# A change to a kernel

A Trainium2 kernel in Tile for eight cores. Each change is traced through the code before it is run; then its result is given, and at the end why.

## The inputs

From the reference program:

~~~python
kernel_name = 'mk_adj_resnorm_d1_adj_r2_d9d0b1'
_drawn_inputs = setup_float32
def setup_float32(seed: int=0):
    np.random.seed(seed)
    _w = jnp.asarray
    def _rec_inputs():
        import jax
        import jax.numpy as jnp
        _gk = jax.random.key(0)
        x = -0.0005207 + 1.001 * jax.random.normal(jax.random.fold_in(_gk, 1), (8192, 128), jnp.float32)
        _a = jax.random.bernoulli(jax.random.fold_in(_gk, 2), 0.000488281, (8192, 8192))
        _a = jnp.logical_or(_a, jnp.swapaxes(_a, -1, -2))
        _a = jnp.logical_or(_a, jnp.eye(8192, dtype=bool))
        _af = _a.astype(jnp.float32)
        adj = _af
        return (x, adj)
    x, adj = _rec_inputs()
    def _L0_gnn_setup():
        import jax, jax.numpy as jnp
        import numpy as np
        NEG_INF = -9000000000000000.0
        NEG_SLOPE = 0.2
        key = jax.random.key(0)
        k1, k2, k3, k4 = jax.random.split(key, 4)
        N, d_in, d_out = (4096, 128, 128)
        x = jax.random.normal(k1, (N, d_in), dtype=jnp.float32)
        adj = jax.random.randint(k2, (N, N), 0, 2).astype(jnp.float32)
        W = jax.random.normal(k3, (d_in, d_out), dtype=jnp.float32) * (1.0 / np.sqrt(d_in))
        a = jax.random.normal(k4, (2 * d_out,), dtype=jnp.float32) * (1.0 / np.sqrt(2 * d_out))
        return {'x': x, 'adj': adj, 'W': W, 'a': a}
    _L0_gnn_all = _L0_gnn_setup()
    _L0_gnn_in = {k: v for k, v in _L0_gnn_all.items() if k in ('W', 'a')}
    del _L0_gnn_all
    return {'x': x, 'adj': adj, 'L0_gnn_W': _L0_gnn_in['W'], 'L0_gnn_a': _L0_gnn_in['a']}
def setup_float32(seed=0):
    import zlib
    import numpy as np
    out = dict(_drawn_inputs(seed))
    spreads = {}
    factors = {}
    for name, (base, spread) in spreads.items():
        noise = np.random.default_rng([zlib.crc32(name.encode()), seed]).standard_normal(out[name].shape)
        drawn = base * np.exp(spread * noise) if base else spread * noise
        out[name] = jnp.asarray(drawn.astype(out[name].dtype))
    for name, factor in factors.items():
        out[name] = (out[name] * factor).astype(out[name].dtype)
    return out
def setup_inputs():
    return {k: jnp.asarray(v).astype(jnp.bfloat16) for k, v in setup_float32(0).items()}
~~~

## The kernel

This version passes the check below.

~~~python
from concourse import bass, mybir
from concourse.libnrt import PhysicalAddress, get_dma_mask_from_physical, logical_to_physical_core_id
BF = mybir.dt.bfloat16
F32 = mybir.dt.float32
Alu = mybir.AluOpType
Act = mybir.ActivationFunctionType
AX = mybir.AxisListType
ENG = mybir.EngineType
D = 128
R = 1024
RT = R // 128
U = 32
NP = 4
PC = 2
NO = RT // PC
LIM = 40.0
LOGK = -40.0
TCLIP = 100.0
SMIN = -LIM - 0.625
def input_shard_spec():
    return {"adj": (("core_a", "core_b", "hbm"), None), "x": (("core_a", "core_b", "hbm"), None)}
def kernel(tc, ins, outs):
    nc = tc.nc
    x, adj, W, a = ins["x"], ins["adj"], ins["L0_gnn_W"], ins["L0_gnn_a"]
    out = outs[0]
    SYNC = mybir.DependencyInfo(mybir.DependencyClass.Sync, mybir.DependencyReason.DATA)
    order, nb = [], 0
    for c in range(16):
        order.append((0, c))
        if c not in (9, 12):
            order.append((1, nb))
            nb += 1
    order += [(1, c) for c in range(nb, 16)]
    QPOS = 31
    POOL_UNITS = {0, 4, 6, 9, 11, 13, 17}
    PLAN = (
        "T0 G0 T1 S0 W1 T2 G1 P1 M1 W0 T3 W2 T4 W3 S4 M2 G2 T5 M3 W5 W4 M0 G3 T6 D0 T7 S6 M5 W7 V0 T8 G4 W6 "
        "M4 T9 W8 T10 S9 M7 G5 A0 T11 W9 W10 M6 S11 P2 G6 M8 M10 G7 A1 T12 W11 M9 W12 T13 G8 M12 S13 G9 T14 "
        "A2 T15 W13 M11 W14 T16 W15 M14 W16 T17 A3 M15 S17 G10 V1 P3 T18 M13 W18 W17 M16 G11 A4 M18 G12 T19 "
        "A5 T20 M17 W19 T21 W20 M19 W21 T22 M20 W22 M21 G13 T23 A6 T24 W23 T25 M22 W24 M23 W25 G14 M24 V2 T26 "
        "T27 W26 M25 A7 W27 M26 G15 T28 T29 M27 W28 W29 M28 E0 T30 T31 W30 Q0 M29 H0 W31 R0 "
    )
    NBUF = 13
    with (
        tc.sbuf_pool(name="const", bufs=1) as cp,
        tc.sbuf_pool(name="adjp", bufs=NBUF) as ap_,
        tc.sbuf_pool(name="work", bufs=3) as wp,
        tc.psum_pool(name="psum", bufs=1) as pp,
        tc.manual_schedule(),
    ):
        def const(name, shape, dtype=F32):
            return cp.tile(shape, dtype, name=name)
        x_own = const("x_own", [128, RT, D], BF)
        w_sb = const("w_sb", [128, D], BF)
        a_sb = const("a_sb", [128, 2, D], BF)
        ident = const("ident", [128, 128], BF)
        ident_f = const("ident_f", [128, 128])
        zero = const("zero", [128, 512], BF)
        eps = const("eps", [128, 1])
        ones = const("ones", [128, 1], BF)
        smin = const("smin", [128, 2])
        logk = const("logk", [128, 1])
        prod = const("prod", [128, 2, D])
        wa = const("wa", [128, 2])
        wa4 = const("wa4", [128, 4], BF)
        wlo = const("wlo", [128, 2])
        wsb = const("wsb", [128, 2, 128], BF)
        wmean = const("wmean", [128, 1])
        wc = const("wc", [128, D], BF)
        xT = [const(f"xT{al}", [128, 2, 64, 4], BF) for al in range(2)]
        xTn = [xT[n // 4][:].rearrange("d h q t -> d (h q t)")[:, n % 4 * 128:n % 4 * 128 + 128] for n in range(RT)]
        xTo = [xT[al][:].rearrange("d h q t -> d t (h q)") for al in range(2)]
        xw_own = [const(f"xw_own{k}", [128, 2, D], BF) for k in range(NP)]
        xw = const("xw", [128, NP, 8, 2, D], BF)
        c_own = const("c_own", [128, RT])
        bt = const("bt", [128, 8, 2, RT])
        b_col, tcol = bt[:, :, 0, :], bt[:, :, 1, :]
        bt_own = const("bt_own", [128, 2, RT])
        bo, t_own = bt_own[:, 0, :], bt_own[:, 1, :]
        s_own = const("s_own", [128, RT])
        ts0 = const("ts0", [128, RT, 4])
        rb = const("rb", [128, 2, 2, 256], BF)
        adjd = const("adjd", [128, RT], BF)
        ro = const("ro", [128, RT])
        wo = const("wo", [128, RT])
        nod = const("nod", [128, RT])
        dfix = const("dfix", [128, RT])
        dg = const("dg", [128, RT, 128], BF)
        rec = const("rec", [128, D + 1])
        every = const("every", [128, 8, RT, D], BF)
        y_all = const("y_all", [128, RT, D], BF)
        xc = const("xc", [128, RT, D])
        xs = const("xs", [128, RT])
        xm = const("xm", [128, RT])
        zs = const("zs", [128, RT, 2, 64])
        v = const("v", [128, RT, D])
        s_cl = [zs[:, 0:4].rearrange("p t h q -> p (t h q)"), v[:, 0:4].rearrange("p t d -> p (t d)")]
        vj = const("vj", [128, PC, D], BF)
        ss = const("ss", [128, RT])
        tclip = const("tclip", [128, RT])
        sq = const("sq", [128, 8, RT])
        okp = const("okp", [128, 1])
        okb = const("okb", [128, 1], BF)
        cnt = const("cnt", [1, 1], mybir.dt.int32)
        rstd = const("rstd", [128, RT])
        rs = const("rs", [128, RT])
        nc.sync.dma_start(out=x_own[:].rearrange("p (a t) d -> p a t d", a=2), in_=x[:, :].rearrange("(a p t) d -> p a t d", a=2, t=4))
        nc.scalar.dma_start(out=w_sb[:], in_=W[:, :])
        nc.sync.dma_start(out=a_sb[:], in_=a[:].rearrange("(o k d) -> o k d", o=1, k=2).to_broadcast([128, 2, D]))
        adj_v = adj[:, :].rearrange("(a p t) (r k j) -> p a t k r j", a=2, t=4, r=8, k=NP)
        adj_t = []
        def load_adj(after=None, part=None):
            u = len(adj_t) - (part == 1)
            if part != 1:
                adj_t.append(ap_.tile([128, 4, 2, 256], BF, name="at"))
            at = adj_t[u]
            al, c = order[u]
            k, r = c // 4, c % 4 * 2
            i = slice(0, 2) if part is None else slice(part, part + 1)
            ld = nc.sync.dma_start(out=at[:, :, i], in_=adj_v[:, al, :, k, r:r + 2, :][:, :, i])
            if after is not None:
                tc.add_manual_dep(ld.ins, after.ins.name, SYNC, reason="behind the exchange")
        for _ in range(2):
            load_adj()
        load_adj(part=0)
        pid = nc.sync.partition_id()
        nc.gpsimd.memset(ident[:], 1.0)
        nc.gpsimd.affine_select(out=ident[:], in_=ident[:], pattern=[[-1, 128]], compare_op=Alu.is_equal,
                                fill=0.0, base=0, channel_multiplier=1)
        nc.vector.memset(zero[:], 0.0)
        nc.vector.memset(logk[:], LOGK)
        nc.vector.memset(smin[:, 0:1], -SMIN)
        nc.vector.memset(smin[:, 1:2], LOGK - 0.8 * SMIN)
        nc.vector.memset(eps[:], 1e-5)
        nc.vector.memset(ones[:], 1.0)
        nc.vector.tensor_copy(ident_f[:], ident[:])
        y_every = nc.dram_tensor("y_every", [128, 8, RT * D], BF)
        ccm = tc.collective(replica_groups=[list(range(8))], shared_outs=[bt[:], xw[:], every[:], y_every[:]], sems=2 + NP + NO)
        cc = ccm.__enter__()
        PT = [pp.tile([128, 2, 1024], BF, name=f"pt{i}") for i in range(3)]
        def pt_bf(i):
            return PT[i % 3][:].rearrange("p h (e t q) -> p h e t q", e=4, t=4)
        def pt_f32(i):
            return PT[i % 3][:].bitcast(F32)
        zT = [pp.tile([128, 512], F32, name=f"zT{al}") for al in range(2)]
        sc = zT[1][:, 256:256 + RT * 4].rearrange("p (n k) -> p n k", k=4)
        for _ in range(6):
            nc.tensor.matmul(zT[1][:, :], zero[:, 0:128], zero[:], start=True, stop=True)
        nc.vector.tensor_tensor(prod[:], a_sb[:], w_sb[:].rearrange("p (o d) -> p o d", o=1).to_broadcast([128, 2, D]),
                                Alu.mult)
        nc.vector.tensor_reduce(out=wa[:], in_=prod[:], axis=AX.X, op=Alu.add)
        ptx = [PT[h][:].rearrange("p a (k r) -> p a k r", r=128) for h in range(2)]
        for h in range(2):
            for k in range(4):
                nc.tensor.transpose(ptx[h][:, 0, k, :], x_own[:, h * 4 + k, :], ident[:])
        nc.scalar.activation(vj[:, 0, :], w_sb[:], Act.Copy, accum_out=wmean[:])
        nc.vector.tensor_copy(xTo[0], ptx[0][:, 0, 0:4])
        nc.scalar.copy(xTo[1], ptx[1][:, 0, 0:4])
        nc.gpsimd.tensor_copy(wa4[:, 0:2], wa[:])
        nc.gpsimd.tensor_tensor(wlo[:], wa[:], wa4[:, 0:2], Alu.subtract)
        nc.gpsimd.tensor_copy(wa4[:, 2:4], wlo[:])
        nc.scalar.mul(wmean[:], wmean[:], -1.0 / D)
        nc.scalar.activation(wc[:], w_sb[:], Act.Identity, bias=wmean[:])
        for n in range(RT):
            nc.tensor.matmul(sc[:, n, :], xTn[n], wa4[:], start=True, stop=True)
        for k in range(2):
            nc.vector.tensor_scalar(wsb[:, k, :], zero[:, 0:128], wa4[:, 2 * k:2 * k + 1], None, Alu.add)
        nc.vector.tensor_copy(ts0[:], sc)
        t_inst = nc.vector.tensor_tensor(t_own, ts0[:, :, 1], ts0[:, :, 3], Alu.add)
        nc.vector.tensor_scalar(tclip[:], t_own, TCLIP, -TCLIP, Alu.min, Alu.max)
        nc.scalar.activation(bo, tclip[:], Act.Exp, bias=logk[:], scale=0.8)
        nc.scalar.activation(c_own[:], tclip[:], Act.Exp, scale=0.2)
        pw = pt_f32(0).rearrange("p a (n d) -> p a n d", d=D)
        sbc = [zT[0][:], pt_f32(2)[:, 0, :]]
        def pw_of(n):
            return zT[1][:, n * 128:(n + 1) * 128] if n < 2 else pw[:, n // 4, n % 4, :]
        def mm_xw(n):
            nc.tensor.matmul(pw_of(n), xTn[n], wc[:], start=True, stop=True)
        mm_xw(0)
        mm_xw(1)
        for al in range(2):
            for h in range(2):
                for k in range(2):
                    nc.tensor.matmul(sbc[al][:, h * 256:(h + 1) * 256], wsb[:, k, :],
                                     xT[al][:, h].rearrange("d q t -> d t q"),
                                     start=k == 0, stop=k == 1)
        for n in range(2, RT):
            mm_xw(n)
        def evac_xw(k, engine):
            c = c_own[:, 2 * k:2 * k + 2]
            if k == 1:
                pass
            elif engine is nc.vector:
                nc.vector.tensor_copy(xw_own[k][:, :, D - 1], c)
            else:
                nc.scalar.copy(xw_own[k][:, :, D - 1], c)
            for e in range(2):
                n = 2 * k + e
                src, dst = pw_of(n)[:, 0:D - 1], xw_own[k][:, e, 0:D - 1]
                if engine is nc.vector:
                    last = nc.vector.tensor_scalar(dst, src, c[:, e:e + 1], None, Alu.mult)
                else:
                    last = nc.scalar.activation(dst, src, Act.Copy, scale=c[:, e:e + 1])
            return last
        nc.scalar.activation(s_cl[0], sbc[0], Act.Relu, bias=smin[:, 0:1])
        e_inst = evac_xw(0, nc.vector)
        nc.vector.tensor_scalar(s_cl[1], sbc[1], SMIN, None, Alu.max)
        inc = cc.remote_dma_broadcast_einops(
            bt[:].rearrange("p r i n -> p r (i n)"), bt_own[:].rearrange("p i n -> p (i n)"), remote_sem=cc.sems[0],
            repeat="R p f -> S p R f")
        def send_xw(k):
            inc = cc.remote_dma_broadcast_einops(
                xw[:, k].rearrange("p r e d -> p r (e d)"), xw_own[k][:].rearrange("p n d -> p (n d)"),
                remote_sem=cc.sems[1 + k], repeat="R p f -> S p R f")
            cc.wait_inc(cc.sems[1 + k], inc, acquire=[xw[:, k]])
        send_xw(0)
        cc.wait_inc(cc.sems[0], inc, acquire=[bt[:]])
        for al in range(2):
            rba = rb[:, al].rearrange("p h f -> p (h f)")
            nc.scalar.activation(rba, s_cl[al], Act.Exp, bias=(smin[:, 1:2], logk[:])[al], scale=-0.8)
        for k in range(1, NP):
            evac_xw(k, nc.scalar)
        nc.gpsimd.tensor_copy(rec[:, 0:D - 1], ident_f[:, 0:D - 1])
        nc.gpsimd.tensor_scalar(rec[:, D - 1:D], ident_f[:, D - 1:D], 1.0, None, Alu.subtract)
        nc.gpsimd.tensor_copy(rec[:, D:D + 1], ident_f[:, D - 1:D])
        def scores():
            nc.vector.tensor_tensor(s_own[:], ts0[:, :, 0], ts0[:, :, 2], Alu.add)
            nc.vector.tensor_scalar(wo[:], s_own[:], SMIN, None, Alu.max)
        def diagonal():
            nc.vector.tensor_scalar(nod[:], adjd[:], 0.0, None, Alu.is_le)
            nc.vector.tensor_tensor(wo[:], bo, ro[:], Alu.max)
            nc.vector.tensor_tensor(dfix[:], wo[:], nod[:], Alu.mult)
        def in_range():
            nc.vector.tensor_tensor(sq[:], tcol, tcol, Alu.mult)
            nc.vector.tensor_scalar(sq[:], sq[:], LIM * LIM, None, Alu.is_le)
            nc.vector.tensor_reduce(out=okp[:], in_=sq[:], axis=AX.XY, op=Alu.min)
            nc.vector.tensor_copy(okb[:], okp[:])
        def diag_matrix(n):
            nc.scalar.activation(dg[:, n, :], ident[:], Act.Copy, scale=dfix[:, n:n + 1])
        def row_sum(t):
            nc.scalar.activation(xc[:, t, :], x_own[:, t, :], Act.Copy, accum_out=xs[:, t:t + 1])
        def center(t):
            nc.scalar.activation(xc[:, t, :], x_own[:, t, :], Act.Identity, bias=xm[:, t:t + 1])
        def scores_r():
            nc.scalar.activation(ro[:], wo[:], Act.Exp, bias=logk[:], scale=-0.8)
        def load_diagonal():
            nc.sync.dma_start(
                out=adjd[:], in_=adj[:, :].flatten()[bass.ds(pid * R, R, 8 * R + 1)].rearrange("(n p) -> p n", n=RT))
        jobs = {"D": [load_diagonal], "V": [scores, diagonal, in_range],
                "A": [lambda: [row_sum(t) for t in range(4)], lambda: [row_sum(t) for t in range(4, 8)],
                      lambda: [scores_r(), nc.scalar.mul(xm[:], xs[:], -1.0 / D)],
                      lambda: [center(t) for t in range(4)],
                      lambda: [diag_matrix(n) for n in range(4)], lambda: [diag_matrix(n) for n in range(4, 8)],
                      lambda: [center(t) for t in range(4, 8)],
                      lambda: nc.scalar.activation(rs[:, 0:1], eps[:], Act.Sqrt)]}
        pts, pTs, gts = {}, {}, {}
        def tile_of(c, e):
            return c // 4, c % 4 * 2 + e // 2, e % 2
        def slot(u):
            return u + 1 + (u > QPOS)
        def stage_tr(u):
            at = adj_t[u]
            pt = pt_bf(slot(u))
            for e in range(4):
                for t in range(4):
                    for h in range(2):
                        q = slice(h * 64, (h + 1) * 64)
                        nc.tensor.transpose(pt[:, h, e, t, :], at[q, t, e // 2, e % 2 * 128:e % 2 * 128 + 128], ident[q, q])
            pts[u] = pt
        def stage_g(c):
            gt = wp.tile([128, 2, 2, 4, 256], BF, name="gt", bufs=7)
            gts[c] = gt
            for e in range(4):
                k, r, e2 = tile_of(c, e)
                n = 2 * k + e2
                nc.vector.tensor_scalar(gt[:, :, :, e, :].rearrange("p a h f -> p (a h) f"),
                                        rb[:].rearrange("p a h f -> p (a h) f"), b_col[:, r, n:n + 1], None, Alu.max)
        avs = {}
        def stage_sign(u):
            avs[u] = wp.tile([128, 2048], BF, name="av", bufs=2)
            nc.scalar.activation(avs[u][:], pts[u].rearrange("p h e t q -> p (h e t q)"), Act.Sign)
        def stage_ew(u):
            al, c = order[u]
            if u == U - 1:
                pTs[u] = wp.tile([128, 2, 4, 256], BF, name="pT", bufs=7)
                for part in range(2):
                    f = lambda ap: ap.rearrange("p h e r -> p (h e) r")[:, :, part * 128:part * 128 + 128]
                    pt = pts[u].rearrange("p h e t q -> p (h e) (t q)")[:, :, part * 128:part * 128 + 128]
                    nc.vector.tensor_tensor(f(pTs[u][:]), pt, f(gts[c][:, al]), Alu.min)
                return
            pTs[u] = wp.tile([128, 2, 4, 256], BF, name="pT", bufs=7)
            g = gts[c][:, al].rearrange("p h e r -> p (h e r)")
            o = pTs[u][:].rearrange("p h e r -> p (h e r)")
            if u in POOL_UNITS:
                nc.gpsimd.tensor_tensor(o, avs[u][:], g, Alu.mult)
            else:
                nc.vector.tensor_tensor(o, pts[u].rearrange("p h e t q -> p (h e t q)"), g, Alu.min)
        done = [0, 0]
        def stage_mm(u, part=None):
            al, c = order[u]
            for e in range(4):
                k, r, e2 = tile_of(c, e)
                w, f = (256, 0) if part is None else (128, 256 * part)
                p = pTs[u][:, :, e, f // 2:f // 2 + w].rearrange("p h (t q) -> p t h q", q=64)
                nc.tensor.matmul(zT[al if part is None else part][:, f:f + 2 * w], xw[:, k, r, e2, :], p,
                                 start=(part == 0 and u == U - 2 or not done[al]) and e == 0,
                                 stop=(part is not None and u == U - 1 or done[al] == (15, 13)[al]) and e == 3,
                                 skip_group_check=part is not None)
            if part == 0:
                return
            done[al] += 1
            if done[al] == 13:
                for n in range(4 * al, 4 * al + 4):
                    h, q0 = n % 4 // 2, n % 2 * 32
                    z = zT[al][:].rearrange("d (t h q) -> d t h q", h=2, q=64)
                    nc.tensor.matmul(
                        z[:, :, h, q0:q0 + 32], xw_own[n // 2][:, n % 2, :], dg[:, n, :].rearrange("k (q t) -> k t q", t=4),
                        start=False, stop=False, skip_group_check=True)
        out_v = out[:, :].rearrange("(r a p t) d -> p a r t d", r=8, a=2, t=4)
        def project(t0, n, slot):
            ph = pt_f32(slot).rearrange("p a (b d) -> p (a b) d", d=1024 // n)
            for k in range(n):
                nc.tensor.matmul(ph[:, k, 0:D + 1], zs[:, t0 + k, :, :].rearrange("p h q -> p (h q)"), rec[:], start=True, stop=True)
            return ph
        def residual(t0, n, ph):
            nc.vector.reciprocal(rs[:, t0:t0 + n], ph[:, :, D])
            for k in range(n):
                t = t0 + k
                nc.vector.scalar_tensor_tensor(v[:, t, :], ph[:, k, 0:D], rs[:, t:t + 1], xc[:, t, :], Alu.mult, Alu.add)
                nc.scalar.activation(vj[:, k % PC, :], v[:, t, :], Act.Square, accum_out=ss[:, t:t + 1])
            ts_ = slice(t0, t0 + n)
            nc.scalar.activation(rstd[:, ts_], ss[:, ts_], Act.Sqrt, bias=eps[:], scale=1.0 / D)
        def finish(t0, n, engine):
            ts_ = slice(t0, t0 + n)
            nc.vector.reciprocal(rstd[:, ts_], rstd[:, ts_])
            for t in range(t0, t0 + n):
                engine.tensor_scalar(y_all[:, t, :], v[:, t, :], rstd[:, t:t + 1], None, Alu.mult)
        def to_rank0(cs):
            for arm in tc.SwitchCoreId([ENG.Pool, ENG.SP]):
                rank = arm.logical % 8
                first = arm.logical - rank
                node = arm.node_id_4
                dst = logical_to_physical_core_id(first, node)
                for c in cs:
                    ts_ = slice(c * PC, (c + 1) * PC)
                    al, t0 = c * PC // 4, c * PC % 4
                    sem = cc.sems[1 + NP + c]
                    if rank:
                        pa = PhysicalAddress.from_phys(dst, node_id=node)
                        cc.remote_dma(every[:, rank, ts_, :], y_all[:, ts_, :], remote_sem=sem, pid=pa.pnc, routing_id=pa.rid,
                                      dma_engine_mask=get_dma_mask_from_physical(int(arm) % 128, dst))
                    else:
                        inc = sum(bin(get_dma_mask_from_physical(logical_to_physical_core_id(first + r, node), dst)).count("1")
                                  for r in range(1, 8))
                        cc.wait_inc(sem, inc, acquire=[every[:, 1:8, ts_, :]])
                        nc.sync.dma_start(out=out_v[:, al, 0, t0:t0 + PC, :], in_=y_all[:, ts_, :])
                        nc.sync.dma_start(out=out_v[:, al, 1:8, t0:t0 + PC, :], in_=every[:, 1:8, ts_, :])
        load_adj(after=t_inst, part=1)
        def first_evac(_):
            nc.scalar.copy(zs[:, 0:4].rearrange("p t h q -> p (t h q)"), zT[0][:])
        def first_project(_):
            first.append(project(0, 4, QPOS + 2))
            cn = pt_f32(QPOS + 2)[0:1, 0, 200:201]
            nc.tensor.matmul(cn, okb[:], ones[:], start=True, stop=True)
            nc.vector.tensor_copy(cnt[:], cn)
        def first_residual(_):
            residual(0, 4, first[0])
        def second_evac(_):
            nc.scalar.copy(zs4, zT[1][:, 0:256])
        zs4 = zs[:, 4:6].rearrange("p t h q -> p (t h q)")
        first = []
        started = 0
        for op in PLAN.split():
            kind, i = op[0], int(op[1:])
            if kind == "T":
                stage_tr(i)
                for _ in range((2, 0, 4)[i] if i < 3 else 0):
                    nc.tensor.matmul(zT[1][:], zero[:, 0:128], zero[:], start=True, stop=True)
                started = i + 1
                while len(adj_t) < min(U, 8 if i < 2 else started + NBUF - 1):
                    load_adj()
            elif kind == "P":
                if i == 1:
                    nc.vector.tensor_copy(xw_own[1][:, :, D - 1], c_own[:, 2:4])
                send_xw(i)
            elif kind in jobs:
                jobs[kind][i]()
            else:
                {"G": stage_g, "S": stage_sign, "W": stage_ew, "M": stage_mm, "E": first_evac, "Q": first_project,
                 "R": first_residual, "H": second_evac}[kind](i)
        finish(0, 4, nc.gpsimd)
        to_rank0([0, 1])
        for u in (U - 2, U - 1):
            for part in range(2):
                stage_mm(u, part)
        nc.vector.tensor_tensor(zs4, zT[0][:, 0:256], zs4, Alu.add)
        nc.scalar.copy(zs[:, 6:8].rearrange("p t h q -> p (t h q)"), zT[1][:, 256:512])
        ph2 = project(4, 2, slot(U - 2))
        ph3 = project(6, 2, slot(U - 1))
        residual(4, 2, ph2)
        residual(6, 2, ph3)
        finish(4, 2, nc.vector)
        to_rank0([2])
        finish(6, 2, nc.vector)
        to_rank0([3])
        safe = nc.values_load(cnt[0:1, 0:1], min_val=0, max_val=128)
        with tc.If(safe < 128):
            def flat(dtype):
                at = ap_.tile([128, 4, 2, 256], BF, name="at")
                return at[:].rearrange("p t r c -> p (t r c)").bitcast(dtype)[:, 0:1024]
            small = const("small", [128, 16])
            mx = const("mx", [128, 8])
            t_row = nc.dram_tensor("t_row", [8 * R], F32)
            for r in range(8):
                nc.gpsimd.dma_start(out=t_row[r * R:(r + 1) * R].rearrange("(n p) -> p n", p=128), in_=tcol[:, r, :])
            def chunk(n, ch):
                at, tr, pen = flat(BF), flat(F32), flat(F32)
                nc.gpsimd.dma_start(out=at, in_=adj[n * 128:(n + 1) * 128, ch * R:(ch + 1) * R])
                nc.gpsimd.dma_start(out=tr, in_=t_row[ch * R:(ch + 1) * R].rearrange("(o c) -> o c", o=1).to_broadcast([128, R]))
                nc.vector.tensor_scalar(pen, at, 0.0, -1e30, Alu.is_le, Alu.mult)
                return tr, pen
            def lrelu(dst, src):
                nc.vector.scalar_tensor_tensor(dst, src, 0.2, src, Alu.mult, Alu.max)
            for n in range(RT):
                s, t = s_own[:, n:n + 1], t_own[:, n:n + 1]
                neg_m, wd, u0, u1 = (small[:, i:i + 1] for i in range(4))
                for ch in range(8):
                    tr, pen = chunk(n, ch)
                    nc.vector.tensor_tensor(pen, pen, tr, Alu.add)
                    nc.vector.tensor_reduce(out=mx[:, ch:ch + 1], in_=pen, axis=AX.X, op=Alu.max)
                nc.vector.tensor_reduce(out=u0, in_=mx[:], axis=AX.X, op=Alu.max)
                nc.vector.tensor_tensor(u0, u0, t, Alu.max)
                nc.vector.tensor_tensor(u0, u0, s, Alu.add)
                lrelu(u1, u0)
                nc.vector.tensor_scalar(neg_m, u1, -1.0, None, Alu.mult)
                zf = zT[0]
                for ch in range(8):
                    tr, pen = chunk(n, ch)
                    z, l, p = flat(F32), flat(F32), flat(BF)
                    nc.vector.tensor_scalar(z, tr, s, None, Alu.add)
                    lrelu(l, z)
                    nc.vector.tensor_scalar(z, tr, TCLIP, -TCLIP, Alu.min, Alu.max)
                    nc.vector.scalar_tensor_tensor(l, z, -0.2, l, Alu.mult, Alu.add)
                    nc.vector.tensor_tensor(l, l, pen, Alu.add)
                    nc.scalar.activation(p, l, Act.Exp, bias=neg_m)
                    pt = PT[ch % 3][:].rearrange("p a (i r) -> p a i r", r=128)
                    for i in range(RT):
                        nc.tensor.transpose(pt[:, 0, i, :], p[:, i * 128:(i + 1) * 128], ident[:])
                    pTf = flat(BF)
                    nc.vector.tensor_copy(pTf, pt[:, 0].rearrange("p i r -> p (i r)"))
                    for i in range(RT):
                        nc.tensor.matmul(zf[:, 0:D], pTf[:, i * 128:(i + 1) * 128], xw[:, i // 2, ch, i % 2, :],
                                         start=ch == 0 and i == 0, stop=False)
                nc.vector.tensor_tensor(u0, s, t, Alu.add)
                lrelu(u1, u0)
                nc.vector.scalar_tensor_tensor(u1, tclip[:, n:n + 1], -0.2, u1, Alu.mult, Alu.add)
                nc.scalar.activation(wd, u1, Act.Exp, bias=neg_m)
                nc.vector.tensor_tensor(wd, wd, nod[:, n:n + 1], Alu.mult)
                nc.vector.tensor_scalar(dg[:, n, :], ident[:], wd, None, Alu.mult)
                nc.tensor.matmul(zf[:, 0:D], dg[:, n, :], xw_own[n // 2][:, n % 2, :], start=False, stop=True)
                h, xr = flat(F32)[:, 0:D], flat(BF)[:, 0:D]
                nc.gpsimd.dma_start(out=xr, in_=x[n * 128:(n + 1) * 128, :])
                nc.vector.reciprocal(u0, zf[:, D - 1:D])
                nc.vector.tensor_scalar(h[:, 0:D - 1], zf[:, 0:D - 1], u0, None, Alu.mult)
                nc.vector.tensor_reduce(out=u1, in_=h[:, 0:D - 1], axis=AX.X, op=Alu.add)
                nc.vector.tensor_scalar(h[:, D - 1:D], u1, -1.0, None, Alu.mult)
                nc.vector.tensor_tensor(h, h, xr, Alu.add)
                nc.vector.tensor_reduce(out=u0, in_=h, axis=AX.X, op=Alu.add)
                nc.vector.tensor_scalar(u0, u0, -1.0 / D, None, Alu.mult)
                nc.vector.tensor_scalar(h, h, u0, None, Alu.add)
                sqh = flat(F32)[:, 0:D]
                nc.vector.tensor_tensor(sqh, h, h, Alu.mult)
                nc.vector.tensor_reduce(out=u0, in_=sqh, axis=AX.X, op=Alu.add)
                nc.scalar.activation(u1, u0, Act.Sqrt, bias=eps[:], scale=1.0 / D)
                nc.vector.reciprocal(u0, u1)
                nc.vector.tensor_scalar(y_all[:, n, :], h, u0, None, Alu.mult)
            inc = cc.remote_dma_broadcast_einops(
                y_every[:], y_all[:].rearrange("p n d -> p (n d)"), remote_sem=cc.sems[1 + NP + NO], repeat="R p f -> S p R f")
            cc.wait_inc(cc.sems[1 + NP + NO], inc, acquire=[y_every[:]])
            nc.gpsimd.dma_start(out=out[:, :].rearrange("(r n p) d -> p r n d", r=8, p=128),
                              in_=y_every[:].rearrange("p r (n d) -> p r n d", n=RT))
        ccm.__exit__(None, None, None)
~~~

## The check

Each version is built for the chip and then run in the instruction-level simulator with its race detector on. The run must end, and the outputs must be finite and agree with the reference within bounds. A version can fail by a data race, a semaphore race, a deadlock, NaN or inf, wrong values, a read of memory that it has not written, or a refusal by the build. The simulator fills memory that was never written with NaN and refuses most reads of bytes that still belong to an earlier tile. Tile gives a tile its slot at its first write; tiles of one tag take their slots in the order in which the code first writes them, while other ready work may be reordered; a deadlock over slots is found when the kernel is built.

## Change 1, to the kernel above

~~~diff
--- before.py
+++ after.py
@@ -27,18 +27,18 @@
     order, nb = [], 0
     for c in range(16):
         order.append((0, c))
-        if c not in (9, 12):
+        if c not in (9, 14):
             order.append((1, nb))
             nb += 1
     order += [(1, c) for c in range(nb, 16)]
     QPOS = 31
-    POOL_UNITS = {0, 4, 6, 9, 11, 13, 17}
+    POOL_UNITS = {0, 1, 6, 9, 11, 13, 17, 19, 24, 26}
     PLAN = (
-        "T0 G0 T1 S0 W1 T2 G1 P1 M1 W0 T3 W2 T4 W3 S4 M2 G2 T5 M3 W5 W4 M0 G3 T6 D0 T7 S6 M5 W7 V0 T8 G4 W6 "
-        "M4 T9 W8 T10 S9 M7 G5 A0 T11 W9 W10 M6 S11 P2 G6 M8 M10 G7 A1 T12 W11 M9 W12 T13 G8 M12 S13 G9 T14 "
-        "A2 T15 W13 M11 W14 T16 W15 M14 W16 T17 A3 M15 S17 G10 V1 P3 T18 M13 W18 W17 M16 G11 A4 M18 G12 T19 "
-        "A5 T20 M17 W19 T21 W20 M19 W21 T22 M20 W22 M21 G13 T23 A6 T24 W23 T25 M22 W24 M23 W25 G14 M24 V2 T26 "
-        "T27 W26 M25 A7 W27 M26 G15 T28 T29 M27 W28 W29 M28 E0 T30 T31 W30 Q0 M29 H0 W31 R0 "
+        "T0 G0 T1 S0 G1 P1 T2 S1 W2 T3 W0 W3 M2 G2 T4 T5 M3 W4 W1 M0 W5 M4 G3 T6 D0 T7 S6 T8 V0 W7 M5 G4 W6 "
+        "T9 M7 S9 W8 T10 M1 G5 A0 T11 W9 M6 W10 P2 S11 M8 G6 M10 A1 G7 T12 W11 T13 W12 M9 S13 G8 T14 M12 A2 "
+        "W14 T15 W13 M11 W15 M14 G9 T16 A3 T17 W16 M15 S17 V1 P3 G10 T18 M16 W17 W18 M13 A4 G11 M18 T19 A5 "
+        "G12 T20 S19 M17 W20 T21 W19 T22 W21 M20 W22 M21 G13 T23 T24 W23 M19 S24 A6 G14 T25 M22 W24 W25 M23 "
+        "G15 V2 M25 T26 T27 S26 A7 M24 W27 T28 W26 M27 W28 T29 M28 W29 E0 T30 T31 W30 Q0 M29 M26 H0 R0 W31 "
     )
     NBUF = 13
     with (
@@ -367,6 +367,8 @@
             residual(0, 4, first[0])
         def second_evac(_):
             nc.scalar.copy(zs4, zT[1][:, 0:256])
+        finish(0, 4, nc.gpsimd)
+        to_rank0([0, 1])
         zs4 = zs[:, 4:6].rearrange("p t h q -> p (t h q)")
         first = []
         started = 0
~~~

### Trace

1. The diff, in order.
 - `if c not in (9, 14)`: changes `order`, so which adjacency block each unit u names.
 - `POOL_UNITS`: ten units, new members 1, 19, 24, 26, and 4 dropped; touches tag `av` (2 slots) and the engine of `stage_ew`.
 - `PLAN`: a new order of T/G/S/W/M and jobs; touches PT banks, tags `gt` (7), `pT` (7), `av` (2), `zT`.
 - Two added lines before `zs4 = ...`: `finish(0, 4, nc.gpsimd)` and `to_rank0([0, 1])`; touch `rstd`, `v`, `y_all`, `every`, sems 5 and 6, `out`. The hunk header goes from 6 lines to 8 with no minus line, and no other hunk touches the tail, so the same two calls after the loop remain.

2. `order` by hand. u=0..17 are (0,0),(1,0)...(0,8),(1,8). Then u18=(0,9), u19=(0,10), u20=(1,9), u21=(0,11), u22=(1,10), u23=(0,12), u24=(1,11), u25=(0,13), u26=(1,12), u27=(0,14), u28=(0,15), u29=(1,13), u30=(1,14), u31=(1,15). al=0 has 16 units, the last u28. al=1 has 14 before u30: nine odd ones up to 17, then 20, 22, 24, 26, 29. The stop test `(15, 13)[al]` still fits both counts.

3. Does M29 before M26 break an accumulation group? For al=1, M29 is the 13th call, so the diagonal matmuls follow it; M26 is the 14th, with `done[1] == 13`, and carries stop. `H0` comes after M26 and `E0` after M28, by which point all sixteen al=0 calls are issued. A4 and A5 issue `diag_matrix` before the 13th call of each half. This closes.

4. Signs and `av` slots. The S entries are 0, 1, 6, 9, 11, 13, 17, 19, 24, 26, exactly `POOL_UNITS`. With two slots, S6 reuses S0's slot (W0 issued before), S9 reuses S1's (W1 before), S11 reuses S6's (W6 before), S24 reuses S17's (W17 before), S26 reuses S19's (W19 before). No cycle appears.

5. PT slots. `slot(u)` is u+1 up to u=31, modulo 3, so T(u) overwrites the bank of u-3. T3 follows S0, T4 follows S1, T5 follows W2, T8 follows W5, T9 follows S6, T12 follows S9. The final ones: T29 follows S26, T30 follows W27, T31 follows W28. Each earlier reader stands ahead of its overwriting transpose, so this closes.

6. `gt` and `pT`. The slot of c=0 serves units 0 and 1, with W0 and W1 issued before G7; that of c=5 serves units 10 and 11, both issued before G12; that of c=8 serves units 16 and 17, both issued before G15. W order starts 2, 3, 0, 4, 1, 5, 7, 6, 8, 11, 9, 10: W6 reuses pT of 2 (M2 issued), W8 that of 3 (M3), W11 that of 0 (M0), W9 that of 4 (M4), W10 that of unit 5 or 1, with M1 and M5 issued before. At the end pT of 26 is held across W28 and W29 only, within seven slots. Sends: P1 precedes M8 (k=1), P2 precedes M16 (k=2), P3 precedes M23 (k=3). Closes.

7. V1 reads `adjd` (D0 earlier) and `ro` (A2 earlier, after V0 wrote `wo`); A4 reads `dfix` after V1. Closes.

8. Now the added calls. Who has written their operands at that point? `finish(0, 4, nc.gpsimd)` issues first `nc.vector.reciprocal(rstd[:, ts_], rstd[:, ts_])` with `ts_ = slice(0, 4)`. `rstd = const("rstd", [128, RT])` is only allocated. Its writers are `nc.scalar.activation(rstd[:, ts_], ss[:, ts_], Act.Sqrt, ...)` in `residual`, and `finish` itself. `residual(0, 4, ...)` is reached only by plan entry R0, inside the loop that comes after the new lines; the later `residual` calls come after the loop. No memset of `rstd` stands in the setup.

9. Could a reorder place the R0 write ahead? Dependencies come from the order in which the code makes the accesses: this reciprocal is traced first, so the later Sqrt write is ordered after it as a write after a read. Also `tc.manual_schedule()` is in force. So the reciprocal reads 128 x 4 fp32 values of a tile that has no earlier write on any schedule. The tile's only claim to a slot is the same instruction that reads it.

10. The neighbouring operand `v[:, 0:4]` does hold something: `s_cl[1]` is a view of it, and `nc.vector.tensor_scalar(s_cl[1], sbc[1], SMIN, ...)` wrote scores there. So the GpSimd `tensor_scalar` would multiply scores by reciprocals of unwritten bytes. The operands are SBUF, legal for GpSimd, which has no PSUM access by the Trainium skill's GPSIMD page; legality is no issue.

11. `to_rank0([0, 1])` then sends `y_all[:, 0:4]` to rank 0 on sems 5 and 6, and the post-loop copy of the call sends again to the same `every` bytes. Rank 0's `out` DMAs read those bytes after the first wait, and nothing printed makes ranks 1 to 7 hold the second send until that read is done. That is a possible race as well, but it sits later than the read in step 8.

12. Weighing. The plan, unit order and slots hold. The premature `finish` reads `rstd` before any write, with certainty and on every core, ahead of the repeated sends. NaN would be the consequence of the same read if it were let through, and a race on `every` is only possible. The forecast is a failure by a read of never-written memory.

Verdict before the run: it reads memory that it has not written, or goes out of bounds (chance of passing: 2 in 100).

### Result

The version read memory that it had not written, or went out of bounds.

~~~text
concourse.bass_interp.WorkerFailure: Worker process crashed during simulation: 1 (exit code 1), 2 (exit code 1), 3 (exit code 1), 4 (exit code 1), 5 (exit code 1), 6 (exit code 1), 7 (exit code 1), 8 (exit code 1)
Worker 1 raised RuntimeError: Attempt to read data for sbuf tensor rstd_159 (id: 57) accessed memory that's uninitialized
(The other workers' errors are in this exception's `raised`, and on stderr.)
~~~

## Trying a fix

Step 8 found this fault: `rstd_159` (id 57) is the tile `rstd`, read by the early `finish(0, 4, nc.gpsimd)`. The message lists workers 1 to 8, so every core fails. Removing both added calls suffices, because the same pair after the loop follows `R0`.

~~~diff
--- before.py
+++ after.py
@@ -368,6 +368,4 @@
         def second_evac(_):
             nc.scalar.copy(zs4, zT[1][:, 0:256])
-        finish(0, 4, nc.gpsimd)
-        to_rank0([0, 1])
         zs4 = zs[:, 4:6].rearrange("p t h q -> p (t h q)")
         first = []
~~~

The remaining `finish(0, 4, nc.gpsimd)` reads `rstd` after `R0` has written it, and columns 0 to 3 are sent once. The new plan, unit order and ten Pool units stay. Recounted, every reused `PT`, `gt`, `pT` and `av` slot has its last reader issued first, and both accumulation groups end before `E0` and `H0`. A fault that the early crash hid is the remaining risk, and a small one. Chance of passing: 91 in 100.

The patched version passed the check.

The run confirms that deleting both early calls is enough; the patched version was not run on a chip. The patch cures the fault without adding order, and gives up only the two added lines. The new unit order, `PLAN` and `POOL_UNITS` stay, and passed together rather than one by one. The same patch removes the doubled send of `to_rank0([0, 1])`, so no other printed place needs mending.

## Why change 1 failed

The case turns on the check's own rule that a version can fail by a read of memory that it has not written. Before the change, the order of the code protected this read: both calls stood only after the loop, and so after `R0`.

On a chip the read would return stale bytes. The code suggests that the later `R0`, `finish` and `to_rank0([0, 1])` overwrite `rstd`, `y_all`, `every` and `out`, so the garbage may be discarded; the harm stays unclear.

The trace in hindsight. Step 8 decided it; steps 9 and 12 follow soundly.

Step 6 is false in its W order and in one span. "W order starts 2, 3, 0, 4, 1, 5, 7, 6, 8, 11, 9, 10": the plan gives 2, 0, 3, 4, 1, 5, 7, 6, 8, 9, 10, 11. With seven slots taken in that order and freed in the plan's M order, W8 follows 3, W9 follows 0, W10 follows 4 and W11 follows 5. M3, M0, M4 and M5 each stand before, so the conclusion survives. "held across W28 and W29 only" omits W30, which precedes M26.

The patched version keeps the new plan and unit order, so the conclusions of steps 2 to 7 held in the simulator. Step 11's second send was never reached in the failing run, and the patched version no longer has it.

To carry over. When a call to a helper is added ahead of a loop that already leads up to the same call, check who has written each tile the helper reads at that point, and whether the old call still stands and repeats its sends.
